# A change to a kernel

A Trainium2 kernel in raw Bass. Each change is traced through the code before it is run; then its result is given, and at the end why.

## The inputs

From the reference program:

~~~python
kernel_name = 'mk_gnn_resnorm_d2_gnn_r8_cd8d7b'
~~~

The reference program's inputs, by name, type and shape:

~~~text
x: float32 [1250, 1024]
src: int32 [40000]
dst: int32 [40000]
edge_type_2: int32 [40000]
L0_gnn_ln_weight: float32 [1024]
L0_gnn_W_rel: float32 [2, 1024, 286]
L0_gnn_W_root: float32 [1024, 286]
L0_gnn_conv_bias: float32 [286]
L0_gnn_wo_weight: float32 [286, 1024]
L1_gnn_ln_in_g: float32 [1024]
L1_gnn_ln_in_b: float32 [1024]
L1_gnn_W1: float32 [1024, 512]
L1_gnn_b1: float32 [512]
L1_gnn_W2: float32 [512, 256]
L1_gnn_b2: float32 [256]
L1_gnn_layer_Wa: float32 [3, 256, 256]
L1_gnn_layer_ba: float32 [3, 256]
L1_gnn_layer_Wb: float32 [3, 256, 256]
L1_gnn_layer_bb: float32 [3, 256]
L1_gnn_layer_ng: float32 [3, 256]
L1_gnn_layer_nb: float32 [3, 256]
L1_gnn_Wd1: float32 [256, 512]
L1_gnn_bd1: float32 [512]
L1_gnn_Wd2: float32 [512, 1024]
L1_gnn_bd2: float32 [1024]
L1_gnn_out_g: float32 [1024]
L1_gnn_out_b: float32 [1024]
~~~

## The kernel

This version passes the check below. Parts that the changes do not touch are left out, as marked.

~~~python
from contextlib import ExitStack
import concourse.bass as bass
from concourse import mybir
ALU = mybir.AluOpType
ACT = mybir.ActivationFunctionType
AX = mybir.AxisListType
F32 = mybir.dt.float32
F32R = mybir.dt.float32r
F16 = mybir.dt.float16
BF16 = mybir.dt.bfloat16
I32 = mybir.dt.int32
N, D, E = 1250, 1024, 40000
P = 125
T = N // P
PM = P // 16 * 16
KD = D // 128
R, F = 2, 286
FW = 3 * F
FH = FW // 2
FA = F // 2
YH = 2 * F + 4
FB = [128, 128, F - 256]
Q, QW = 4, D // 4
J = 4
H = 2
JH = J // H
LOW = 128
G = E // (P * J)
GP = G + 4
W = 11
NW = -(-N // W)
C = T * W
ND = N + 24
H1, HB, L = 512, 256, 3
K1, K2 = H1 // 128, HB // 128
SPAN = 16
ROUND = 1.5 * 2 ** 18
UG = KD + 1
PIECES = ((0, 1), (1, 2), (2, 4), (4, 6), (6, 8))
C0, CS = 374, 300
CH = [(0, 250), (250, 500), (750, 500)]
LAG = 3
CUT = 416
EPS0, EPS = 1e-6, 1e-5
def graph_kernel(nc, x, src, dst, typ, ln_w, w_rel, w_root, conv_b, wo, g_in, b_in, w1, b1, w2, b2,
                 wa, ba, wb, bb, ng, nb, wd1, bd1, wd2, bd2, g_out, b_out, out):
    with ExitStack() as ctx:
        top = [16512]
        def at(off, name, shape, dt):
            return nc.alloc_sbuf_tensor_at(name, shape, dt, offset=off)
        def size(shape, dt):
            n = 2 if dt in (F16, BF16) else 4
            for k in shape[1:]:
                n *= k
            return -(-n // 32) * 32
        def stack(base, items):
            got = []
            for name, shape, dt in items:
                got.append(at(base, name, shape, dt))
                base += size(shape, dt)
            return got, base
        (adj, ident, eps0, epsc, xt, bign, rs0, zero, rc), base = stack(top[0], [
            ("adj", [P, R, T, ND], F32R), ("ident", [128, 128], F32), ("eps0", [P, 1], F32),
            ("epsc", [P, 1], F32), ("xt", [P, D], F32), ("bign", [1, 2], I32), ("rs0", [P, 1], F32), ("zero", [P, 1], F32), ("rc", [P, 2, 2], F32)])
        y_base = base
        (y_hi, y_lo, y_root), base = stack(base, [
            ("y_hi", [P, T, YH], F32R), ("y_lo", [P, T, 2 * F], F32R), ("y_root", [P, T, F], F32)])
        lo_base = y_base + size([P, T, YH], F32R)
        y_f = at(lo_base, "y_f", [P, T, 2 * F], F32)
        (junk1,), end = stack(lo_base + 8 * 4 * 2 * F, [("junk1", [P, D], F32)])
        assert end <= base - size([P, T, F], F32)
        (src_i, dst_i, typ_i, e_code, e_mark, bounds, lnw8, iota_r), end = stack(base - size([P, T, F], F32), [
            (n, [G, J * P], d) for n, d in (("src_i", I32), ("dst_i", I32), ("typ_i", I32), ("e_code", F32), ("e_mark", F32))] + [
            ("bounds", [G, 2 * H], F32), ("lnw8", [KD, 128], F32), ("iota_r", [128, 128], F32)])
        assert end <= base
        (e_low, e_blk, gaps, ends), end = stack(lo_base + 4 * 4 * 2 * F, [
            ("e_low", [G, J * P], F32), ("e_blk", [G, J * P], F32), ("gaps", [1, 480], F32), ("ends", [1, 2, H * G], F32)])
        assert end <= lo_base + 8 * 4 * 2 * F
        p1 = base
        (w_all, xn, xnT, oh_low, oh_code, iota_c, iota_l, iota_i, edge, farC, codeF, lnw,
         mini, miniF, small1, signs), end1 = stack(p1, [
             ("w_all", [128, KD, FW], F32), ("xn", [P, D], F32), ("xnT", [128, KD, P], F32),
             ("oh_low", [P, 2, H, LOW, JH], BF16), ("oh_code", [P, 2, H, R * C, JH], BF16),
             ("iota_c", [P, R * C, JH], F16), ("iota_l", [P, LOW, JH], F16), ("iota_i", [128, 1], F32),
             ("edge", [P, 2, GP, J], F16), ("farC", [P, GP, J], F32),
             ("codeF", [P, GP, J], F16), ("lnw", [128, KD], F32),
             ("mini", [1, GP * H], I32), ("miniF", [1, GP * H], F32), ("small1", [P, 8], F32), ("signs", [1, 8], F32)])
        root_base = p1 - size([P, T, F], F32)
# ... lines 89 to 94 left out
        def x_of(v):
            return (xt, xn)[v]
        def x1(t):
            return x1_first[:, t] if t < 6 else x1_rest[:, t - 6] if t < 9 else xt[:]
# ... lines 99 to 103 left out
        (rT, wd1_s, wd2_s, nb_b, wb_s), end = stack(adj1, [
            ("rT", [128, K2, N], F32), ("wd1_s", [128, K2, H1], F32), ("wd2_s", [128, K1, D], F32),
            ("nb_b", [P, L, HB], F32), ("wb_s", [128, K2, HB], F32)])
        z_base = max(end, end3)
        (zT,), end = stack(z_base, [("zT", [128, K2, N], F32)])
        assert end <= adj1_end, (end, adj1_end)
        adj_x = at(top[0], "adj_x", [P, R, T, ND], F32)
        (dT, h3T, x_bo, s5, ot), end5 = stack(top[0], [
            ("dT", [128, K1, 2 * P], F32), ("h3T", [128, K2, 2 * P], F32), ("x_bo", [P, 2, D], F32),
            ("s5", [P, 2, D], F32), ("ot", [P, 2, D], F32)])
        assert end5 <= adj1
# ... lines 115 to 120 left out
        (w5, junk), end = stack(y_base + size([P, T, HB], F32) + size([128, K2, HB], F32) + size([128, K1, 2 * P], F32), [
            ("w5", [P, 2, D], F32), ("junk", [P, D], F32)])
        assert end <= end4
        (dT_odd,), end = stack(y_base + size([P, T, HB], F32) + size([128, K2, HB], F32), [("dT_odd", [128, K1, 2 * P], F32)])
# ... lines 125 to 131 left out
        pb = ctx.enter_context(nc.psum_tensor("banks", [128, 8, 512], F32))
        def sem(name):
            return ctx.enter_context(nc.semaphore(name))
        def tiled(a):
            return a.rearrange("(t p) d -> t p d", p=P)
# ... lines 137 to 146 left out
        lnw_ps, lnw_set, lows_ready, far_copied, far_ready, warm_set, bounds_ready, bounds_ps = (
            sem(n) for n in ("lnw_ps", "lnw_set", "lows_ready", "far_copied", "far_ready", "warm_set", "bounds_ready",
                             "bounds_ps"))
# ... lines 150 to 153 left out
        iotas, adj_zero, small_set = sem("iotas"), sem("adj_zero"), sem("small_set")
        adj_rest = sem("adj_rest")
        prep, edges_ready, edges_ps, codes_ready = (sem("prep"), sem("edges_ready"), sem("edges_ps"),
                                                    sem("codes_ready"))
        onehots, counts_mm, first_added, counts_free = (sem("onehots"), sem("counts_mm"), sem("first_added"),
                                                        sem("counts_free"))
# ... lines 160 to 162 left out
        s_codes, s_onehots, s_counts_mm, s_added = (sem("s_codes"), sem("s_onehots"),
                                                    sem("s_counts_mm"), sem("s_added"))
# ... lines 165 to 174 left out
        xh_ready, xhT_ps, hT_lo, hT_hi, r1_mm, r1_done, h_mm, h_done = (
            sem(n) for n in ("xh_ready", "xhT_ps", "hT_lo", "hT_hi", "r1_mm", "r1_done", "h_mm",
                             "h_done"))
        z_mm, z_lo, z_hi, wa_mm, r_lo, r_hi, wb_mm, z_b, z_stats, z_mv, z_sd, z_rstd = (
            sem(n) for n in ("z_mm", "z_lo", "z_hi", "wa_mm", "r_lo", "r_hi", "wb_mm", "z_b",
                             "z_stats", "z_mv", "z_sd", "z_rstd"))
        z_gain, z_bias = sem("z_gain"), sem("z_bias")
        hi_done, lo_done, adj_full = sem("hi_done"), sem("lo_done"), sem("adj_full")
        y_split, ones_set, crowd, big_ready, wide_set = (sem("y_split"), sem("ones_set"), sem("crowd"), sem("big_ready"),
                                                        sem("wide_set"))
# ... lines 185 to 188 left out
            sem(n) for n in ("o_gain", "o_res", "f_sq", "f_mv", "f_sd", "f_rstd", "f_shift", "f_done",
                             "xo_done"))
        tails_set = sem("tails_set")
        half_done, out_half = sem("half_done"), sem("out_half")
        half_mm, half_res, half_mean, half_sq, half_bias = (sem(n) for n in ("half_mm", "half_res", "half_mean", "half_sq",
                                                                            "half_bias"))
        out_done = [sem(f"out_done{u}") for u in range(2)]
        def window(b, q):
            return pb[0:P, b, q * R * C:(q + 1) * R * C].rearrange("p (r b w) -> p r b w", r=R, w=W)
        def wait_apart(eng, s, value):
            eng.wait_ge(s, 1)
            eng.wait_ge(s, value)
        block = ctx.enter_context(nc.Block())
        row_parts = (slice(0, PM), slice(PM, P))
        def load_w(eng, q):
            ks = slice(*PIECES[q])
            part = slice(ks.start * 128, ks.stop * 128)
            eng.dma_start(w_all[:, ks, 0:F], w_root[part].rearrange("(k p) f -> p k f", p=128)).then_inc(w_in[q], 16)
            for r in range(R):
                eng.dma_start(w_all[:, ks, (r + 1) * F:(r + 2) * F],
                              w_rel[r, part].rearrange("(k p) f -> p k f", p=128)).then_inc(w_in[q], 16)
        def zeros(n):
            return zero[:, 0:1].rearrange("p (a b) -> p a b", a=1).broadcast_to([P, T, n])
        @block.sync
        def _(sp):
            def load_x(t, v):
                for rows in row_parts:
                    sp.dma_start(x_of(v)[rows], x_t[t][rows]).then_inc(xs_in[v], 16)
            load_x(0, 0)
            sp.dma_start(lnw8[:], ln_w.rearrange("(k p) -> k p", p=128)).then_inc(lnw_in, 16)
            for q in range(len(PIECES)):
                load_w(sp, q)
# ... lines 221 to 344 left out
        def _(act):
            for s in (xnT_copied, y_copied, hT_lo, r1_done, d1_done):
                act.sem_inc(s, 1)
            def filled(r, cols, n):
                return act.activation(adj[:, r, :, cols], zeros(n), ACT.Copy)
            def squares(t, v):
                act.wait_ge(xs_in[v], 32)
                act.activation(junk1[:], x_of(v)[:], ACT.Square, accum_out=small1[:, v:v + 1]).then_inc(xn_sq, 1)
            def root_of(t, v):
                act.wait_ge(xn_sq, t + 1)
                act.activation(small1[:, 2 + v:3 + v], small1[:, v:v + 1], ACT.Sqrt, bias=eps0[:, 0:1],
                               scale=1.0 / D).then_inc(xn_sd, 1)
            def weigh(q):
                for i in range(4):
                    k = 4 * q + i
                    ins = act.activation(xnT[:, k], pb[:, 6 + q, i * P:(i + 1) * P], ACT.Copy,
                                         scale=lnw[:, k:k + 1])
                ins.then_inc(xnT_copied, 1)
            def evacuate(t, v):
                wait_apart(act, proj_mm, 1 + t * 2 + 2)
                act.wait_ge(xn_rstd, t + 1)
                root, hi = y_root[:, bass.ds(t, 1)], y_hi[:, bass.ds(t, 1)]
                root, hi = root.rearrange("p o f -> p (o f)"), hi.rearrange("p o f -> p (o f)")
                rstd = small1[:, 4 + v:5 + v]
                act.activation(root, pb[0:P, 2 + 2 * v, 0:F], ACT.Copy, scale=rstd)
                act.activation(hi[:, 2:2 + FA], pb[0:P, 2 + 2 * v, F:FH], ACT.Copy, scale=rstd)
                act.activation(hi[:, 2 + FA:2 + 2 * F], pb[0:P, 3 + 2 * v, 0:FH], ACT.Copy, scale=rstd)
                whole = y_f[:, bass.ds(t, 1)].rearrange("p o f -> p (o f)")
                act.activation(whole[:, 0:FA], pb[0:P, 2 + 2 * v, F:FH], ACT.Copy, scale=rstd)
                act.activation(whole[:, FA:2 * F], pb[0:P, 3 + 2 * v, 0:FH], ACT.Copy, scale=rstd).then_inc(y_copied, 1)
            def tile_of_1(t, v, uses, last, cleared=None):
                act.wait_ge(xnT_ps, t * 2 + 2)
                act.wait_ge(proj_mm, 1 + t * 2)
                weigh(1)
                if not last:
                    act.wait_ge(xs_in[1 - v], uses)
                    act.activation(junk1[:], x_of(1 - v)[:], ACT.Square,
                                   accum_out=small1[:, 1 - v:2 - v]).then_inc(xn_sq, 1)
                    act.wait_ge(xn_rstd, t)
                    root_of(t + 1, 1 - v)
                    act.wait_ge(xnT_ps, t * 2 + 3)
                    act.wait_ge(proj_mm, 1 + t * 2 + 1)
                    weigh(0)
                if cleared is not None:
                    filled(1 - v, bass.ds(cleared, CS), CS).then_inc(adj_rest, 1)
                evacuate(t, v)
            act.wait_ge(small_set, 1)
            act.activation(small1[:, 6:7], eps0[:, 0:1], ACT.Sqrt)
            for a, d, done in ((dst_i, dst, dst_in), (src_i, src, src_in), (typ_i, typ, typ_in)):
                act.dma_start(a[:], d.rearrange("(g e) -> g e", g=G)).then_inc(done, 16)
            act.wait_ge(lnw_ps, 1)
            act.copy(lnw[:], pb[:, 4, 480:480 + KD]).then_inc(lnw_set, 1)
            act.wait_ge(lnw_set, 1)
            act.wait_ge(xnT_ps, 1)
            weigh(0)
            act.wait_ge(xnT_ps, 2)
            weigh(1)
            squares(0, 0)
            root_of(0, 0)
            act.wait_ge(small_set, 3)
            filled(0, slice(0, C0), C0).then_inc(adj_zero, 1)
            act.wait_ge(codes_ready, 1)
            act.copy(farC[:, 0:G], pb[0:P, 1, 0:J * G].rearrange("p (j g) -> p g j", j=J)).then_inc(far_copied, 1)
            act.wait_ge(xnT_ps, 3)
            act.wait_ge(proj_mm, 1 + 1)
            weigh(0)
            squares(1, 1)
            root_of(1, 1)
            evacuate(0, 0)
            with act.Fori(0, T // 2 - 2) as i:
                tile_of_1(i * 2 + 1, 1, i * 32 + 64, False, i * CS + C0)
                tile_of_1(i * 2 + 2, 0, i * 32 + 64, False, i * CS + C0)
            for t in (T - 3, T - 2):
                tile_of_1(t, t % 2, 32 * ((t + 1) // 2) + 32, False)
            tile_of_1(T - 1, 1, None, True)
            def elu_parts_of(t):
                act.wait_ge(neg_part, t + 1)
                act.activation(ybuf[:, 2], ybuf[:, 1], ACT.Exp)
                act.activation(ybuf[:, 3], ybuf[:, 0], ACT.Relu).then_inc(elu_parts, 1)
            def turned(t, b=4):
                act.wait_ge(yT_ps, t + 1)
                act.wait_ge(wo_mm, 1 + Q * t)
                act.copy(yT[:, 0:2].rearrange("p k n -> p (k n)"), pb[:, b, 0:2 * P])
                act.copy(yT[:, 2], pb[:, b + 1, 0:P]).then_inc(yT_copied, 1)
            def first_sd(t):
                act.wait_ge(res_mv, t + 1)
# ... lines 431 to 597 left out
        def _(pe):
            for s in (proj_mm, wo_mm, r1_mm, h_mm, d1_mm, d2_mm,):
                pe.sem_inc(s, 1)
            def turn_edges(f, a):
                for j in range(J):
                    ins = pe.transpose(pb[0:P, f, j * G:(j + 1) * G], a[:, j * P:(j + 1) * P], ident[0:G, 0:G])
                return ins
            def count(b):
                for q in range(H):
                    for j in range(JH):
                        ins = pe.matmul(pb[:, b, q * R * C:(q + 1) * R * C], oh_low[:, b, q, :, j],
                                        oh_code[:, b, q, :, j], start=(j == 0), stop=(j == JH - 1))
                return ins
            def turn(q, v):
                for i in range(4):
                    k = 4 * q + i
                    ins = pe.transpose(pb[:, 6 + q, i * P:(i + 1) * P], x_of(v)[:, k * 128:(k + 1) * 128], ident[0:P, 0:P])
                ins.then_inc(xnT_ps, 1)
            def products(u, v):
                for n in range(2):
                    ins = pe.matmul(pb[0:P, 2 + 2 * v + n, 0:FH], xnT[:, u], w_all[:, u, n * FH:(n + 1) * FH],
                                    start=(u == 0), stop=(u == KD - 1))
                if u in (3, KD - 1):
                    ins.then_inc(proj_mm, 1)
            def tile_of_1(t, v, g0, odd, rows, uses):
                def row(r):
                    pe.wait_ge(onehots, g0 + r + 1)
                    pe.wait_ge(counts_free, g0 + r + 1)
                    count((odd + r) % 2).then_inc(counts_mm, 1)
                extra = rows - KD
                for u in range(KD):
                    row(u if u <= 4 else u + extra)
                    if u == 0:
                        pe.wait_ge(xnT_copied, 1 + t * 2)
                        turn(1, v)
                        pe.wait_ge(xnT_copied, 1 + t * 2 + 1)
                        pe.wait_ge(y_copied, t)
                    if u == 4:
                        pe.wait_ge(xnT_copied, 1 + t * 2 + 2)
                        if uses is not None:
                            pe.wait_ge(xs_in[1 - v], uses)
                            turn(0, 1 - v)
                        if extra:
                            row(5)
                    products(u, v)
# ... lines 643 to 655 left out
            for u in range(KD):
# ... lines 657 to 663 left out
                if u == 2:
                    pe.wait_ge(bounds_ready, 1)
                    for i in range(2 * H):
                        ins = pe.transpose(pb[0:1, 4 + i // H, i % H * G:(i % H + 1) * G], bounds[:, i:i + 1], ident[0:G, 0:G])
# ... lines 668 to 670 left out
                    turn_edges(0, e_low)
                if u == 5:
                    pe.wait_ge(edges_ready, 1)
                    turn_edges(1, e_code).then_inc(edges_ps, 1)
                if u == KD - 1:
                    pe.wait_ge(xs_in[1], 32)
                    turn(0, 1)
                products(u, 0)
            pe.wait_ge(codes_ready, 1)
            pe.wait_ge(far_copied, 1)
            with pe.Fori(0, T // 2 - 1) as i:
                tile_of_1(i * 2 + 1, 1, i * (2 * UG), 0, UG, i * 32 + 64)
                tile_of_1(i * 2 + 2, 0, i * (2 * UG) + UG, UG % 2, UG, i * 32 + 64)
# ... lines 684 to 717 left out
            def chunk_of_3(c, last, b0=4):
# ... lines 719 to 734 left out
                pe.wait_ge(w2_in, 16)
                pe.wait_ge(h_done, 1 + c * 2)
                for u in range(2):
                    for k in range(K1):
# ... lines 739 to 741 left out
            def relations(kind, a):
                for t in range(T):
                    if t >= 2:
                        pe.wait_ge(pre_elu, t - 1)
                    b = 2 * (t % 2)
                    for s in range(T):
                        if t > 0 and s == (T - 2 if t == 1 else T // 2):
                            turn_elu(t - 1)
                        if s == T - 1 and t == 0:
                            pe.wait_ge(y_split, 2 + T)
                        for r in range(R):
                            w0 = 2 * (1 - r)
# ... lines 754 to 763 left out
            pe.wait_ge(ones_set, 2)
            pe.wait_ge(y_split, 1 + T)
            with pe.If(big > 0):
                with pe.Fori(0, NW * G) as i:
                    pe.wait_ge(s_onehots, i + 1)
                    count(0).then_inc(s_counts_mm, 1)
                pe.wait_ge(adj_done, 1)
                relations(F32, adj_x)
            with pe.Else():
# ... lines 773 to 926 left out
                decode_2(c, 1, 1)
        @block.vector
        def _(dve):
            for s in (hT_hi, h_done, z_b, y_split, y_split, counts_free, counts_free, adj_rest, adj_rest):
                dve.sem_inc(s, 1)
            dve.memset(oh_code[:, 0], 0.0).then_inc(warm_set, 1)
            dve.memset(eps0[:], EPS0).then_inc(small_set, 1)
            dve.memset(epsc[:], EPS).then_inc(small_set, 1)
            dve.memset(zero[:], 0.0).then_inc(small_set, 1)
            dve.wait_ge(iotas, 2)
            dve.tensor_scalar(ident[:], iota_r[:], iota_i[:, 0:1], None, ALU.is_equal).then_inc(small_set, 1)
            dve.tensor_copy(iota_l[:], iota_r[0:P].rearrange("p (n o) -> p n o", o=1).broadcast_to([P, LOW, JH]))
            dve.memset(mini[:], 0)
            dve.memset(edge[:], 0.0)
            dve.memset(farC[:], 0.0).then_inc(prep, 1)
            dve.wait_ge(small_set, 4)
            dve.tensor_copy(adj[:, 1, :, 0:C0], zeros(C0)).then_inc(adj_zero, 1)
            dve.wait_ge(iotas, 3)
            dve.tensor_scalar(iota_c[:], iota_c[:], 1.0 / 32, None, ALU.mult)
            steps = [1]
            def step(ins):
                ins.then_inc(prep, 1)
                steps[0] += 1
                dve.wait_ge(prep, steps[0])
            def halves(a):
                return a[:].rearrange("g (q e) -> g q e", q=H)
            dve.wait_ge(dst_in, 16)
            dve.tensor_reduce(bounds[:, 0:H], halves(dst_i), AX.X, ALU.min)
            dve.tensor_reduce(bounds[:, H:2 * H], halves(dst_i), AX.X, ALU.max).then_inc(bounds_ready, 1)
            dve.wait_ge(src_in, 16)
            step(dve.tensor_scalar(e_blk[:], src_i[:], -float(P // 2), 1.0 / (32 * P), ALU.add, ALU.mult))
            step(dve.tensor_scalar(e_blk[:], e_blk[:], ROUND, None, ALU.add))
            step(dve.tensor_scalar(e_blk[:], e_blk[:], -ROUND, None, ALU.add))
            dve.scalar_tensor_tensor(e_low[:], e_blk[:], -float(32 * P), src_i[:], ALU.mult, ALU.add).then_inc(lows_ready, 1)
            dve.wait_ge(typ_in, 16)
            step(dve.scalar_tensor_tensor(e_mark[:], typ_i[:], 0.5, e_blk[:], ALU.mult, ALU.add))
            for q in range(H):
                part = slice(q * JH * P, (q + 1) * JH * P)
                ins = dve.scalar_tensor_tensor(e_code[:, part], dst_i[:, part], bounds[:, q:q + 1], e_mark[:, part],
                                               ALU.subtract, ALU.add)
            ins.then_inc(edges_ready, 1)
            dve.wait_ge(xn_sd, 1)
# ... lines 969 to 974 left out
            crowds = [0]
            def sift(ins):
                ins.then_inc(crowd, 1)
                crowds[0] += 1
                dve.wait_ge(crowd, crowds[0])
            NG = G * H
            NS = NG - SPAN
            dve.memset(gaps[0:1, NG - 1:NG], 0.0)
            dve.tensor_tensor(gaps[0:1, 0:NG - 1], ends[0:1, 0, 1:NG], ends[0:1, 0, 0:NG - 1], ALU.subtract)
            dve.scalar_tensor_tensor(gaps[0:1, NG:NG + NS], ends[0:1, 0, SPAN:NG], -float(W), ends[0:1, 0, 0:NS], ALU.add, ALU.subtract)
            dve.scalar_tensor_tensor(gaps[0:1, 2 * NG + NS:2 * NG + NS + 3], iota_r[0:1, 7:20:6], 50.0,
                                     ends[0:1, 0, 4 * UG - 1:12 * UG:4 * UG], ALU.mult, ALU.subtract)
            sift(dve.scalar_tensor_tensor(gaps[0:1, NG + NS:2 * NG + NS], ends[0:1, 0], float(W - 1), ends[0:1, 1], ALU.add, ALU.subtract))
            sift(dve.tensor_reduce(signs[0:1, 0:1], gaps[0:1, 0:2 * NG + NS + 3], AX.X, ALU.min))
            dve.tensor_scalar(bign[0:1, 1:2], signs[0:1, 0:1], 0.0, None, ALU.is_ge)
            dve.tensor_scalar(bign[0:1, 0:1], signs[0:1, 0:1], 0.0, None, ALU.is_lt).then_inc(big_ready, 1)
            dve.wait_ge(edges_ps, 1)
            dve.tensor_copy(edge[:, 0, 0:G], pb[0:P, 0, 0:J * G].rearrange("p (j g) -> p g j", j=J))
            dve.tensor_copy(edge[:, 1, 0:G], pb[0:P, 1, 0:J * G].rearrange("p (j g) -> p g j", j=J)).then_inc(codes_ready, 1)
            dve.wait_ge(codes_ready, 1)
            def spread_out(a, g, n):
                return a[:, bass.ds(g, 1)].rearrange("p o (q j) -> p (o q) j", q=H).rearrange(
                    "p q (o j) -> p q o j", o=1).broadcast_to([P, H, n, JH])
            def both(a, n):
                return a[:].rearrange("p (o n) j -> p o n j", o=1).broadcast_to([P, H, n, JH])
            def lows(g, b):
                return dve.tensor_tensor(oh_low[:, b], both(iota_l, LOW), spread_out(edge[:, 0], g, LOW), ALU.is_equal)
            def codes(g, b, code):
                return dve.tensor_tensor(oh_code[:, b], both(iota_c, R * C), spread_out(code, g, R * C), ALU.is_equal)
            for g in range(2):
                lows(g, g)
                codes(g, g, edge[:, 1]).then_inc(onehots, 1)
            dve.wait_ge(adj_zero, 2)
            def bases(g):
                return nc.values_load_multi_w_load_instructions(
                    mini[0:1, bass.ds(g * H, H)], engines=[mybir.EngineType.DVE], min_val=0, max_val=N,
                    skip_runtime_bounds_check_because="the least dst of a half row, and every dst is a node")[1]
            def place(base, b, q, placed, done):
                if placed:
                    cols = adj[:, :, :, bass.ds(base[q], W)]
                    dve.tensor_tensor(cols, cols, window(b, q), ALU.add).then_inc(done, 1)
                else:
                    dve.sem_inc(done, 1)
            def tile_of_1(t, v, g0, odd, rows, placed):
                base = bases(g0)
                for u in range(rows):
                    if u == 5:
                        dve.wait_ge(y_copied, t)
                        dve.wait_ge(xn_sd, t + 1)
                        dve.reciprocal(small1[:, 4 + v:5 + v], small1[:, 2 + v:3 + v]).then_inc(xn_rstd, 1)
                    g, b = g0 + u, (odd + u) % 2
                    dve.wait_ge(counts_mm, g + 1)
                    dve.wait_ge(counts_free, g + 2)
                    place(base, b, 0, placed, first_added)
                    more = rows == UG or u + 2 < rows
                    if more:
                        lows(g + 2, b)
                    dve.wait_ge(first_added, g + 1)
                    place(base, b, 1, placed, counts_free)
                    if more:
                        codes(g + 2, b, edge[:, 1]).then_inc(onehots, 1)
                    if u + 1 < rows:
                        base = bases(g + 1)
            def counted(placed):
                with dve.Fori(0, T // 2 - 1) as i:
                    dve.wait_ge(adj_rest, i * 2 + 2)
                    tile_of_1(i * 2 + 1, 1, i * (2 * UG), 0, UG, placed)
                    tile_of_1(i * 2 + 2, 0, i * (2 * UG) + UG, UG % 2, UG, placed)
                tile_of_1(T - 1, 1, (T - 2) * UG, 0, G - (T - 2) * UG, placed)
            def far_counted():
                dve.wait_ge(counts_free, G + 2)
                dve.wait_ge(onehots, G)
                dve.wait_ge(far_copied, 1)
                dve.tensor_scalar(farC[:], farC[:], float(W), None, ALU.add).then_inc(far_ready, 1)
                dve.tensor_scalar(miniF[:], mini[:], -float(W), None, ALU.add).then_inc(far_ready, 1)
                dve.wait_ge(far_ready, 2)
                with dve.Fori(1, NW + 1) as w:
                    dve.tensor_scalar(farC[:], farC[:], -float(W), None, ALU.add).then_inc(s_codes, 1)
                    dve.tensor_scalar(miniF[:], miniF[:], float(W), float(N), ALU.add, ALU.min).then_inc(s_codes, 1)
                    dve.wait_ge(s_codes, w * 4 - 2)
                    dve.tensor_copy(codeF[:], farC[:]).then_inc(s_codes, 1)
                    dve.tensor_copy(mini[:], miniF[:]).then_inc(s_codes, 1)
                    with dve.Fori(0, G) as g:
                        dve.wait_ge(s_codes, w * 4)
                        lows(g, 0)
                        codes(g, 0, codeF).then_inc(s_onehots, 1)
                        dve.wait_ge(s_counts_mm, w * G - G + g + 1)
                        base = bases(g)
                        for q in range(H):
                            cols = adj_x[:, :, :, bass.ds(base[q], W)]
                            dve.tensor_tensor(cols, cols, window(0, q), ALU.add).then_inc(s_added, 1)
                            dve.wait_ge(s_added, (w * G - G + g) * H + q + 1)
            def after_counts():
                dve.memset(small1[:, 7:8], 0.0).then_inc(adj_done, 1)
                dve.wait_ge(cb_in, 16)
                dve.wait_ge(y_copied, 1 + T)
                dve.memset(tails[:], 0.0).then_inc(tails_set, 1)
                dve.wait_ge(tails_set, 1)
# ... lines 1073 to 1153 left out
            def into_encoder():
# ... lines 1155 to 1167 left out
                first_h(0)
                dve.memset(rs0[:], 0.0).then_inc(adj_full, 1)
            dve.wait_ge(big_ready, 1)
            fine = dve.value_load(bign[0:1, 1:2], min_val=0, max_val=1)
# ... lines 1172 to 1175 left out
                into_encoder()
            with dve.Else():
                counted(False)
                dve.wait_ge(adj_rest, 2 * (T // 2 - 1))
                dve.memset(adj_x[:], 0.0).then_inc(wide_set, 1)
                dve.wait_ge(wide_set, 1)
                far_counted()
# ... lines 1183 to 1313 left out
_INS = ['x', 'src', 'dst', 'edge_type_2', 'L0_gnn_ln_weight', 'L0_gnn_W_rel', 'L0_gnn_W_root',
# ... lines 1315 to 1318 left out
def kernel(**inputs):
# ... lines 1320 to 1325 left out
    for name in _INS:
        a = _np.ascontiguousarray(inputs[name])
        arrays[f"in_{name}"] = a
        args.append(nc.dram_tensor(f"in_{name}", a.shape, _mybir.dt.from_np(a.dtype), kind="ExternalInput").ap())
    out = nc.dram_tensor("out_x", (N, D), F32, kind="ExternalOutput").ap()
# ... lines 1331 to 1334 left out
~~~

## The check

Each version is built for the chip and then run in the instruction-level simulator with its race detector on. The run must end, and the outputs must be finite and agree with the reference within bounds. A version can fail by a data race, a semaphore race, a deadlock, NaN or inf, wrong values, a read of memory that it has not written, or a refusal by the build. The simulator fills memory that was never written with NaN and refuses most reads of bytes that still belong to an earlier tile. The race detector takes semaphore waits and drains, with what follows from them, as order. Queue order serves between TensorE's matmuls and transposes, except in the row-tile case below; on another engine it does not order a compute instruction's write after an earlier compute instruction's read, whatever the distance. It also counts as data races, when nothing orders them, two engines on one PSUM bank and 32-partition quadrant, reads included; two matmuls from different row tiles of one tiling mode into one bank and quadrant; and two Pool instructions in which different Q7 cores both read or both write the same 16 partitions, the cores being counted from each operand's start partition. A wait on an engine's compute instruction covers its earlier compute instructions. Most reads of SBUF or PSUM bytes last written under another tensor's name are refused, padding included.

## Change 1, to the kernel above

~~~diff
--- before.py
+++ after.py
@@ -9,6 +9,7 @@
 F16 = mybir.dt.float16
 BF16 = mybir.dt.bfloat16
 I32 = mybir.dt.int32
+U8 = mybir.dt.uint8
 N, D, E = 1250, 1024, 40000
 P = 125
 T = N // P
@@ -33,7 +34,10 @@
 ND = N + 24
 H1, HB, L = 512, 256, 3
 K1, K2 = H1 // 128, HB // 128
-SPAN = 16
+SECOND = 256.0
+UNITS = float(2 ** 23)
+DONE = 2 * P
+FAR = 1e6
 ROUND = 1.5 * 2 ** 18
 UG = KD + 1
 PIECES = ((0, 1), (1, 2), (2, 4), (4, 6), (6, 8))
@@ -59,9 +63,9 @@
                 got.append(at(base, name, shape, dt))
                 base += size(shape, dt)
             return got, base
-        (adj, ident, eps0, epsc, xt, bign, rs0, zero, rc), base = stack(top[0], [
+        (adj, ident, eps0, epsc, xt, bign, rs0, zero, rc, units), base = stack(top[0], [
             ("adj", [P, R, T, ND], F32R), ("ident", [128, 128], F32), ("eps0", [P, 1], F32),
-            ("epsc", [P, 1], F32), ("xt", [P, D], F32), ("bign", [1, 2], I32), ("rs0", [P, 1], F32), ("zero", [P, 1], F32), ("rc", [P, 2, 2], F32)])
+            ("epsc", [P, 1], F32), ("xt", [P, D], F32), ("bign", [1, 2], I32), ("rs0", [P, 1], F32), ("zero", [P, 1], F32), ("rc", [P, 2, 2], F32), ("units", [P, 1], F32)])
         y_base = base
         (y_hi, y_lo, y_root), base = stack(base, [
             ("y_hi", [P, T, YH], F32R), ("y_lo", [P, T, 2 * F], F32R), ("y_root", [P, T, F], F32)])
@@ -69,20 +73,21 @@
         y_f = at(lo_base, "y_f", [P, T, 2 * F], F32)
         (junk1,), end = stack(lo_base + 8 * 4 * 2 * F, [("junk1", [P, D], F32)])
         assert end <= base - size([P, T, F], F32)
-        (src_i, dst_i, typ_i, e_code, e_mark, bounds, lnw8, iota_r), end = stack(base - size([P, T, F], F32), [
-            (n, [G, J * P], d) for n, d in (("src_i", I32), ("dst_i", I32), ("typ_i", I32), ("e_code", F32), ("e_mark", F32))] + [
-            ("bounds", [G, 2 * H], F32), ("lnw8", [KD, 128], F32), ("iota_r", [128, 128], F32)])
+        (src_i, dst_i, typ_i, e_code, e_val, bounds, fourths, tests, lnw8, iota_r), end = stack(base - size([P, T, F], F32), [
+            (n, [G, J * P], d) for n, d in (("src_i", I32), ("dst_i", I32), ("typ_i", I32), ("e_code", F32), ("e_val", F32))] + [
+            ("bounds", [G, 2 * H], F32), ("fourths", [G, 2, J], F32), ("tests", [G, 2 * J + 1], F32), ("lnw8", [KD, 128], F32), ("iota_r", [128, 128], F32)])
         assert end <= base
         (e_low, e_blk, gaps, ends), end = stack(lo_base + 4 * 4 * 2 * F, [
             ("e_low", [G, J * P], F32), ("e_blk", [G, J * P], F32), ("gaps", [1, 480], F32), ("ends", [1, 2, H * G], F32)])
         assert end <= lo_base + 8 * 4 * 2 * F
         p1 = base
-        (w_all, xn, xnT, oh_low, oh_code, iota_c, iota_l, iota_i, edge, farC, codeF, lnw,
+        (w_all, xn, xnT, oh_low, oh_code, oh_both, iota_c, iota_m, iota_l, iota_i, edge, value, farC, codeF, lnw,
          mini, miniF, small1, signs), end1 = stack(p1, [
              ("w_all", [128, KD, FW], F32), ("xn", [P, D], F32), ("xnT", [128, KD, P], F32),
-             ("oh_low", [P, 2, H, LOW, JH], BF16), ("oh_code", [P, 2, H, R * C, JH], BF16),
-             ("iota_c", [P, R * C, JH], F16), ("iota_l", [P, LOW, JH], F16), ("iota_i", [128, 1], F32),
-             ("edge", [P, 2, GP, J], F16), ("farC", [P, GP, J], F32),
+             ("oh_low", [P, 2, H, LOW, JH], BF16), ("oh_code", [P, 1, H, R * C, JH], BF16),
+             ("oh_both", [P, 2, H, C, JH], BF16),
+             ("iota_c", [P, R * C, JH], F16), ("iota_m", [P, C, JH], F16), ("iota_l", [P, LOW, JH], F16), ("iota_i", [128, 1], F32),
+             ("edge", [P, 2, GP, J], F16), ("value", [P, GP, J], F16), ("farC", [P, GP, J], F32),
              ("codeF", [P, GP, J], F16), ("lnw", [128, KD], F32),
              ("mini", [1, GP * H], I32), ("miniF", [1, GP * H], F32), ("small1", [P, 8], F32), ("signs", [1, 8], F32)])
         root_base = p1 - size([P, T, F], F32)
@@ -108,6 +113,8 @@
         (zT,), end = stack(z_base, [("zT", [128, K2, N], F32)])
         assert end <= adj1_end, (end, adj1_end)
         adj_x = at(top[0], "adj_x", [P, R, T, ND], F32)
+        cnt = at(top[0], "cnt", [P, T, ND], F32)
+        digits = at(top[0], "digits", [P, T, ND, 4], U8)
         (dT, h3T, x_bo, s5, ot), end5 = stack(top[0], [
             ("dT", [128, K1, 2 * P], F32), ("h3T", [128, K2, 2 * P], F32), ("x_bo", [P, 2, D], F32),
             ("s5", [P, 2, D], F32), ("ot", [P, 2, D], F32)])
@@ -189,11 +196,14 @@
             sem(n) for n in ("o_gain", "o_res", "f_sq", "f_mv", "f_sd", "f_rstd", "f_shift", "f_done",
                              "xo_done"))
         tails_set = sem("tails_set")
+        second_set, parted, codes_set = sem("second_set"), sem("parted"), sem("codes_set")
         half_done, out_half = sem("half_done"), sem("out_half")
         half_mm, half_res, half_mean, half_sq, half_bias = (sem(n) for n in ("half_mm", "half_res", "half_mean", "half_sq",
                                                                             "half_bias"))
         out_done = [sem(f"out_done{u}") for u in range(2)]
         def window(b, q):
+            return pb[0:P, b, q * C:(q + 1) * C].rearrange("p (b w) -> p b w", w=W)
+        def far_window(b, q):
             return pb[0:P, b, q * R * C:(q + 1) * R * C].rearrange("p (r b w) -> p r b w", r=R, w=W)
         def wait_apart(eng, s, value):
             eng.wait_ge(s, 1)
@@ -207,8 +217,8 @@
             for r in range(R):
                 eng.dma_start(w_all[:, ks, (r + 1) * F:(r + 2) * F],
                               w_rel[r, part].rearrange("(k p) f -> p k f", p=128)).then_inc(w_in[q], 16)
-        def zeros(n):
-            return zero[:, 0:1].rearrange("p (a b) -> p a b", a=1).broadcast_to([P, T, n])
+        def empty(n):
+            return units[:, 0:1].rearrange("p (a b) -> p a b", a=1).broadcast_to([P, T, n])
         @block.sync
         def _(sp):
             def load_x(t, v):
@@ -345,8 +355,14 @@
         def _(act):
             for s in (xnT_copied, y_copied, hT_lo, r1_done, d1_done):
                 act.sem_inc(s, 1)
-            def filled(r, cols, n):
-                return act.activation(adj[:, r, :, cols], zeros(n), ACT.Copy)
+            def filled(cols, n):
+                return act.activation(cnt[:, :, cols], empty(n), ACT.Copy)
+            def part(k, cols):
+                act.activation(adj[:, 1, :, cols], digits[:, :, cols, 1:2].rearrange("p t n o -> p t (n o)"),
+                               ACT.Copy).then_inc(second_set, 1)
+                act.wait_ge(second_set, k + 1)
+                act.activation(adj[:, 0, :, cols], digits[:, :, cols, 0:1].rearrange("p t n o -> p t (n o)"),
+                               ACT.Copy).then_inc(parted, 1)
             def squares(t, v):
                 act.wait_ge(xs_in[v], 32)
                 act.activation(junk1[:], x_of(v)[:], ACT.Square, accum_out=small1[:, v:v + 1]).then_inc(xn_sq, 1)
@@ -372,7 +388,7 @@
                 whole = y_f[:, bass.ds(t, 1)].rearrange("p o f -> p (o f)")
                 act.activation(whole[:, 0:FA], pb[0:P, 2 + 2 * v, F:FH], ACT.Copy, scale=rstd)
                 act.activation(whole[:, FA:2 * F], pb[0:P, 3 + 2 * v, 0:FH], ACT.Copy, scale=rstd).then_inc(y_copied, 1)
-            def tile_of_1(t, v, uses, last, cleared=None):
+            def tile_of_1(t, v, uses, last, cleared=None, complete=None):
                 act.wait_ge(xnT_ps, t * 2 + 2)
                 act.wait_ge(proj_mm, 1 + t * 2)
                 weigh(1)
@@ -386,9 +402,12 @@
                     act.wait_ge(proj_mm, 1 + t * 2 + 1)
                     weigh(0)
                 if cleared is not None:
-                    filled(1 - v, bass.ds(cleared, CS), CS).then_inc(adj_rest, 1)
+                    filled(bass.ds(cleared, CS), CS).then_inc(adj_rest, 1)
+                if complete is not None:
+                    act.wait_ge(counts_free, complete * (2 * UG) + 2 * UG + 2)
+                    part(complete, bass.ds(complete * DONE, DONE))
                 evacuate(t, v)
-            act.wait_ge(small_set, 1)
+            act.wait_ge(small_set, 3)
             act.activation(small1[:, 6:7], eps0[:, 0:1], ACT.Sqrt)
             for a, d, done in ((dst_i, dst, dst_in), (src_i, src, src_in), (typ_i, typ, typ_in)):
                 act.dma_start(a[:], d.rearrange("(g e) -> g e", g=G)).then_inc(done, 16)
@@ -401,9 +420,8 @@
             weigh(1)
             squares(0, 0)
             root_of(0, 0)
-            act.wait_ge(small_set, 3)
-            filled(0, slice(0, C0), C0).then_inc(adj_zero, 1)
-            act.wait_ge(codes_ready, 1)
+            act.wait_ge(edges_ps, 1)
+            act.copy(value[:, 0:G], pb[0:P, 4, 160:160 + J * G].rearrange("p (j g) -> p g j", j=J)).then_inc(far_copied, 1)
             act.copy(farC[:, 0:G], pb[0:P, 1, 0:J * G].rearrange("p (j g) -> p g j", j=J)).then_inc(far_copied, 1)
             act.wait_ge(xnT_ps, 3)
             act.wait_ge(proj_mm, 1 + 1)
@@ -411,12 +429,16 @@
             squares(1, 1)
             root_of(1, 1)
             evacuate(0, 0)
-            with act.Fori(0, T // 2 - 2) as i:
+            tile_of_1(1, 1, 64, False, C0)
+            tile_of_1(2, 0, 64, False)
+            with act.Fori(1, T // 2 - 2) as i:
                 tile_of_1(i * 2 + 1, 1, i * 32 + 64, False, i * CS + C0)
-                tile_of_1(i * 2 + 2, 0, i * 32 + 64, False, i * CS + C0)
-            for t in (T - 3, T - 2):
-                tile_of_1(t, t % 2, 32 * ((t + 1) // 2) + 32, False)
-            tile_of_1(T - 1, 1, None, True)
+                tile_of_1(i * 2 + 2, 0, i * 32 + 64, False, None, i - 1)
+            tile_of_1(T - 3, 1, 32 * (T // 2 - 1) + 32, False)
+            tile_of_1(T - 2, 0, 32 * (T // 2 - 1) + 32, False, None, T // 2 - 3)
+            tile_of_1(T - 1, 1, None, True, None, T // 2 - 2)
+            act.wait_ge(counts_free, G + 2)
+            part(T // 2 - 1, slice(N - DONE, N))
             def elu_parts_of(t):
                 act.wait_ge(neg_part, t + 1)
                 act.activation(ybuf[:, 2], ybuf[:, 1], ACT.Exp)
@@ -598,11 +620,17 @@
         def _(pe):
             for s in (proj_mm, wo_mm, r1_mm, h_mm, d1_mm, d2_mm,):
                 pe.sem_inc(s, 1)
-            def turn_edges(f, a):
+            def turn_edges(f, a, c0=0):
                 for j in range(J):
-                    ins = pe.transpose(pb[0:P, f, j * G:(j + 1) * G], a[:, j * P:(j + 1) * P], ident[0:G, 0:G])
+                    ins = pe.transpose(pb[0:P, f, c0 + j * G:c0 + (j + 1) * G], a[:, j * P:(j + 1) * P], ident[0:G, 0:G])
                 return ins
             def count(b):
+                for q in range(H):
+                    for j in range(JH):
+                        ins = pe.matmul(pb[:, b, q * C:(q + 1) * C], oh_low[:, b, q, :, j],
+                                        oh_both[:, b, q, :, j], start=(j == 0), stop=(j == JH - 1))
+                return ins
+            def far_count(b):
                 for q in range(H):
                     for j in range(JH):
                         ins = pe.matmul(pb[:, b, q * R * C:(q + 1) * R * C], oh_low[:, b, q, :, j],
@@ -671,13 +699,15 @@
                     turn_edges(0, e_low)
                 if u == 5:
                     pe.wait_ge(edges_ready, 1)
+                    pe.wait_ge(prep, 9)
+                    turn_edges(4, e_val, 160)
                     turn_edges(1, e_code).then_inc(edges_ps, 1)
                 if u == KD - 1:
                     pe.wait_ge(xs_in[1], 32)
                     turn(0, 1)
                 products(u, 0)
             pe.wait_ge(codes_ready, 1)
-            pe.wait_ge(far_copied, 1)
+            pe.wait_ge(far_copied, 2)
             with pe.Fori(0, T // 2 - 1) as i:
                 tile_of_1(i * 2 + 1, 1, i * (2 * UG), 0, UG, i * 32 + 64)
                 tile_of_1(i * 2 + 2, 0, i * (2 * UG) + UG, UG % 2, UG, i * 32 + 64)
@@ -743,6 +773,8 @@
                 for t in range(T):
                     if t >= 2:
                         pe.wait_ge(pre_elu, t - 1)
+                    if t % 2 == 0:
+                        pe.wait_ge(parted, t // 2 + 1)
                     b = 2 * (t % 2)
                     for s in range(T):
                         if t > 0 and s == (T - 2 if t == 1 else T // 2):
@@ -766,7 +798,7 @@
             with pe.If(big > 0):
                 with pe.Fori(0, NW * G) as i:
                     pe.wait_ge(s_onehots, i + 1)
-                    count(0).then_inc(s_counts_mm, 1)
+                    far_count(0).then_inc(s_counts_mm, 1)
                 pe.wait_ge(adj_done, 1)
                 relations(F32, adj_x)
             with pe.Else():
@@ -927,42 +959,54 @@
                 decode_2(c, 1, 1)
         @block.vector
         def _(dve):
-            for s in (hT_hi, h_done, z_b, y_split, y_split, counts_free, counts_free, adj_rest, adj_rest):
+            for s in (hT_hi, h_done, z_b, y_split, y_split, counts_free, counts_free, adj_rest):
                 dve.sem_inc(s, 1)
             dve.memset(oh_code[:, 0], 0.0).then_inc(warm_set, 1)
             dve.memset(eps0[:], EPS0).then_inc(small_set, 1)
             dve.memset(epsc[:], EPS).then_inc(small_set, 1)
+            dve.memset(units[:], UNITS)
             dve.memset(zero[:], 0.0).then_inc(small_set, 1)
             dve.wait_ge(iotas, 2)
             dve.tensor_scalar(ident[:], iota_r[:], iota_i[:, 0:1], None, ALU.is_equal).then_inc(small_set, 1)
             dve.tensor_copy(iota_l[:], iota_r[0:P].rearrange("p (n o) -> p n o", o=1).broadcast_to([P, LOW, JH]))
             dve.memset(mini[:], 0)
             dve.memset(edge[:], 0.0)
+            dve.memset(value[:], 0.0)
             dve.memset(farC[:], 0.0).then_inc(prep, 1)
             dve.wait_ge(small_set, 4)
-            dve.tensor_copy(adj[:, 1, :, 0:C0], zeros(C0)).then_inc(adj_zero, 1)
+            dve.memset(cnt[:, :, 0:C0], UNITS).then_inc(adj_zero, 1)
             dve.wait_ge(iotas, 3)
+            dve.tensor_scalar(iota_m[:], iota_c[:, 0:C], 1.0 / 32, None, ALU.mult).then_inc(iotas, 1)
+            dve.wait_ge(iotas, 4)
             dve.tensor_scalar(iota_c[:], iota_c[:], 1.0 / 32, None, ALU.mult)
             steps = [1]
             def step(ins):
                 ins.then_inc(prep, 1)
                 steps[0] += 1
                 dve.wait_ge(prep, steps[0])
-            def halves(a):
-                return a[:].rearrange("g (q e) -> g q e", q=H)
+            dst_4 = dst_i[:].rearrange("g (j e) -> g j e", j=J)
+            low_4, high_4 = fourths[:, 0], fourths[:, 1]
             dve.wait_ge(dst_in, 16)
-            dve.tensor_reduce(bounds[:, 0:H], halves(dst_i), AX.X, ALU.min)
-            dve.tensor_reduce(bounds[:, H:2 * H], halves(dst_i), AX.X, ALU.max).then_inc(bounds_ready, 1)
+            dve.tensor_reduce(low_4, dst_4, AX.X, ALU.min)
+            step(dve.tensor_reduce(high_4, dst_4, AX.X, ALU.max))
+            dve.tensor_tensor(bounds[:, 0:H], low_4[:, 0:J:2], low_4[:, 1:J:2], ALU.min)
+            dve.tensor_tensor(tests[:, 0:J], high_4, low_4, ALU.subtract)
+            dve.tensor_tensor(tests[:, J + H:2 * J], high_4[:, 0:J:2], high_4[:, 1:J:2], ALU.max)
+            step(dve.scalar_tensor_tensor(tests[:, J:J + H], low_4[:, 1:J:2], 1.0, high_4[:, 0:J:2], ALU.add, ALU.subtract))
+            step(dve.tensor_reduce(tests[:, 2 * J:2 * J + 1], tests[:, 0:J + H], AX.X, ALU.min))
+            step(dve.tensor_scalar(tests[:, 2 * J:2 * J + 1], tests[:, 2 * J:2 * J + 1], 1.0, FAR, ALU.is_lt, ALU.mult))
+            dve.tensor_scalar(bounds[:, H:2 * H], tests[:, J + H:2 * J], tests[:, 2 * J:2 * J + 1], None,
+                              ALU.add).then_inc(bounds_ready, 1)
             dve.wait_ge(src_in, 16)
             step(dve.tensor_scalar(e_blk[:], src_i[:], -float(P // 2), 1.0 / (32 * P), ALU.add, ALU.mult))
             step(dve.tensor_scalar(e_blk[:], e_blk[:], ROUND, None, ALU.add))
             step(dve.tensor_scalar(e_blk[:], e_blk[:], -ROUND, None, ALU.add))
             dve.scalar_tensor_tensor(e_low[:], e_blk[:], -float(32 * P), src_i[:], ALU.mult, ALU.add).then_inc(lows_ready, 1)
             dve.wait_ge(typ_in, 16)
-            step(dve.scalar_tensor_tensor(e_mark[:], typ_i[:], 0.5, e_blk[:], ALU.mult, ALU.add))
+            dve.tensor_scalar(e_val[:], typ_i[:], SECOND - 1.0, 1.0, ALU.mult, ALU.add)
             for q in range(H):
                 part = slice(q * JH * P, (q + 1) * JH * P)
-                ins = dve.scalar_tensor_tensor(e_code[:, part], dst_i[:, part], bounds[:, q:q + 1], e_mark[:, part],
+                ins = dve.scalar_tensor_tensor(e_code[:, part], dst_i[:, part], bounds[:, q:q + 1], e_blk[:, part],
                                                ALU.subtract, ALU.add)
             ins.then_inc(edges_ready, 1)
             dve.wait_ge(xn_sd, 1)
@@ -978,14 +1022,14 @@
                 crowds[0] += 1
                 dve.wait_ge(crowd, crowds[0])
             NG = G * H
-            NS = NG - SPAN
             dve.memset(gaps[0:1, NG - 1:NG], 0.0)
-            dve.tensor_tensor(gaps[0:1, 0:NG - 1], ends[0:1, 0, 1:NG], ends[0:1, 0, 0:NG - 1], ALU.subtract)
-            dve.scalar_tensor_tensor(gaps[0:1, NG:NG + NS], ends[0:1, 0, SPAN:NG], -float(W), ends[0:1, 0, 0:NS], ALU.add, ALU.subtract)
-            dve.scalar_tensor_tensor(gaps[0:1, 2 * NG + NS:2 * NG + NS + 3], iota_r[0:1, 7:20:6], 50.0,
+            dve.tensor_tensor(gaps[0:1, 0:NG - 1], ends[0:1, 0, 1:NG], ends[0:1, 1, 0:NG - 1], ALU.subtract)
+            dve.scalar_tensor_tensor(gaps[0:1, 2 * NG:2 * NG + 3], iota_r[0:1, 7:20:6], 50.0,
                                      ends[0:1, 0, 4 * UG - 1:12 * UG:4 * UG], ALU.mult, ALU.subtract)
-            sift(dve.scalar_tensor_tensor(gaps[0:1, NG + NS:2 * NG + NS], ends[0:1, 0], float(W - 1), ends[0:1, 1], ALU.add, ALU.subtract))
-            sift(dve.tensor_reduce(signs[0:1, 0:1], gaps[0:1, 0:2 * NG + NS + 3], AX.X, ALU.min))
+            dve.scalar_tensor_tensor(gaps[0:1, 2 * NG + 3:2 * NG + 7], iota_r[0:1, 5:21:5], -50.0,
+                                     ends[0:1, 0, 4 * UG:16 * UG + 1:4 * UG], ALU.mult, ALU.add)
+            sift(dve.scalar_tensor_tensor(gaps[0:1, NG:2 * NG], ends[0:1, 0], float(W - 1), ends[0:1, 1], ALU.add, ALU.subtract))
+            sift(dve.tensor_reduce(signs[0:1, 0:1], gaps[0:1, 0:2 * NG + 7], AX.X, ALU.min))
             dve.tensor_scalar(bign[0:1, 1:2], signs[0:1, 0:1], 0.0, None, ALU.is_ge)
             dve.tensor_scalar(bign[0:1, 0:1], signs[0:1, 0:1], 0.0, None, ALU.is_lt).then_inc(big_ready, 1)
             dve.wait_ge(edges_ps, 1)
@@ -999,19 +1043,26 @@
                 return a[:].rearrange("p (o n) j -> p o n j", o=1).broadcast_to([P, H, n, JH])
             def lows(g, b):
                 return dve.tensor_tensor(oh_low[:, b], both(iota_l, LOW), spread_out(edge[:, 0], g, LOW), ALU.is_equal)
-            def codes(g, b, code):
-                return dve.tensor_tensor(oh_code[:, b], both(iota_c, R * C), spread_out(code, g, R * C), ALU.is_equal)
+            def far_codes(g, b):
+                return dve.tensor_tensor(oh_code[:, b], both(iota_c, R * C), spread_out(codeF, g, R * C), ALU.is_equal)
+            def codes(g, b):
+                return dve.tensor_tensor(oh_both[:, b], both(iota_m, C), spread_out(edge[:, 1], g, C), ALU.is_equal)
+            def weighed_codes(g, b):
+                dve.wait_ge(codes_set, g + 1)
+                return dve.tensor_tensor(oh_both[:, b], oh_both[:, b], spread_out(value, g, C), ALU.mult)
+            dve.wait_ge(far_copied, 1)
             for g in range(2):
+                codes(g, g).then_inc(codes_set, 1)
                 lows(g, g)
-                codes(g, g, edge[:, 1]).then_inc(onehots, 1)
-            dve.wait_ge(adj_zero, 2)
+                weighed_codes(g, g).then_inc(onehots, 1)
+            dve.wait_ge(adj_zero, 1)
             def bases(g):
                 return nc.values_load_multi_w_load_instructions(
                     mini[0:1, bass.ds(g * H, H)], engines=[mybir.EngineType.DVE], min_val=0, max_val=N,
                     skip_runtime_bounds_check_because="the least dst of a half row, and every dst is a node")[1]
             def place(base, b, q, placed, done):
                 if placed:
-                    cols = adj[:, :, :, bass.ds(base[q], W)]
+                    cols = cnt[:, :, bass.ds(base[q], W)]
                     dve.tensor_tensor(cols, cols, window(b, q), ALU.add).then_inc(done, 1)
                 else:
                     dve.sem_inc(done, 1)
@@ -1028,25 +1079,28 @@
                     place(base, b, 0, placed, first_added)
                     more = rows == UG or u + 2 < rows
                     if more:
+                        codes(g + 2, b).then_inc(codes_set, 1)
                         lows(g + 2, b)
                     dve.wait_ge(first_added, g + 1)
                     place(base, b, 1, placed, counts_free)
                     if more:
-                        codes(g + 2, b, edge[:, 1]).then_inc(onehots, 1)
+                        weighed_codes(g + 2, b).then_inc(onehots, 1)
                     if u + 1 < rows:
                         base = bases(g + 1)
             def counted(placed):
                 with dve.Fori(0, T // 2 - 1) as i:
-                    dve.wait_ge(adj_rest, i * 2 + 2)
+                    dve.wait_ge(adj_rest, i + 1)
                     tile_of_1(i * 2 + 1, 1, i * (2 * UG), 0, UG, placed)
                     tile_of_1(i * 2 + 2, 0, i * (2 * UG) + UG, UG % 2, UG, placed)
                 tile_of_1(T - 1, 1, (T - 2) * UG, 0, G - (T - 2) * UG, placed)
             def far_counted():
                 dve.wait_ge(counts_free, G + 2)
                 dve.wait_ge(onehots, G)
-                dve.wait_ge(far_copied, 1)
-                dve.tensor_scalar(farC[:], farC[:], float(W), None, ALU.add).then_inc(far_ready, 1)
-                dve.tensor_scalar(miniF[:], mini[:], -float(W), None, ALU.add).then_inc(far_ready, 1)
+                dve.wait_ge(far_copied, 2)
+                dve.tensor_scalar(miniF[:], mini[:], -float(W), None, ALU.add)
+                dve.tensor_scalar(value[:], value[:], 1.0, 0.5, ALU.is_gt, ALU.mult).then_inc(far_ready, 1)
+                dve.wait_ge(far_ready, 1)
+                dve.scalar_tensor_tensor(farC[:], farC[:], float(W), value[:], ALU.add, ALU.add).then_inc(far_ready, 1)
                 dve.wait_ge(far_ready, 2)
                 with dve.Fori(1, NW + 1) as w:
                     dve.tensor_scalar(farC[:], farC[:], -float(W), None, ALU.add).then_inc(s_codes, 1)
@@ -1057,12 +1111,12 @@
                     with dve.Fori(0, G) as g:
                         dve.wait_ge(s_codes, w * 4)
                         lows(g, 0)
-                        codes(g, 0, codeF).then_inc(s_onehots, 1)
+                        far_codes(g, 0).then_inc(s_onehots, 1)
                         dve.wait_ge(s_counts_mm, w * G - G + g + 1)
                         base = bases(g)
                         for q in range(H):
                             cols = adj_x[:, :, :, bass.ds(base[q], W)]
-                            dve.tensor_tensor(cols, cols, window(0, q), ALU.add).then_inc(s_added, 1)
+                            dve.tensor_tensor(cols, cols, far_window(0, q), ALU.add).then_inc(s_added, 1)
                             dve.wait_ge(s_added, (w * G - G + g) * H + q + 1)
             def after_counts():
                 dve.memset(small1[:, 7:8], 0.0).then_inc(adj_done, 1)
@@ -1176,7 +1230,8 @@
                 into_encoder()
             with dve.Else():
                 counted(False)
-                dve.wait_ge(adj_rest, 2 * (T // 2 - 1))
+                dve.wait_ge(adj_rest, T // 2 - 1)
+                dve.wait_ge(parted, T // 2)
                 dve.memset(adj_x[:], 0.0).then_inc(wide_set, 1)
                 dve.wait_ge(wide_set, 1)
                 far_counted()
~~~

### Trace

1. The diff in order.
- Constants: `U8`, `SECOND`, `UNITS`, `DONE`, `FAR`; `SPAN` goes.
- SBUF: adds `units`, `e_val` (for `e_mark`), `fourths`, `tests`, `oh_both`, `iota_m`, `value`; `oh_code` shrinks to one slot.
- Aliases `cnt` and `digits` at `top[0]`, over `adj`.
- Semaphores `second_set`, `parted`, `codes_set`; `window` now spans C columns, with `far_window` for the wide path; `zeros` becomes `empty`.
- ACT: `filled` writes `cnt`; `part` decodes bytes into `adj`; the wait on `codes_ready` goes; `value` is copied from bank 4, then `farC` from bank 1; the tile loop is partly unrolled.
- PE: `turn_edges(4, e_val, 160)` after `prep` 9; `count` reads `oh_both`; `far_copied` 2; `relations` waits on `parted`.
- DVE: one preset of `adj_rest` fewer, new bounds tests, new gap tests, `codes`/`weighed_codes`, and the wide path.

2. Space, first the y_root overlay: `size([P, T, F], F32)` is 11440 rounded to 11456. Five edge arrays take 10000, `bounds` 32, `fourths` 32, `tests` 36 rounded to 64, `lnw8` 512, `iota_r` 512, which makes 11152. It fits. The first phase: 16512 + 101920 + 512 + 64 + 4096 + 96 + 32 + 32 = 123264; y buffers 23040 + 22880 + 11456 give 180640; `w_all` 27456, `xn` 4096, `xnT` 4000 give 216192; one-hots 2048 + 896 + 1760 give 220896; iotas 896 + 448 + 512 + 32 give 222784; `edge` 1344, `value` 672, `farC` 1344, `codeF` 672, `lnw` 32, `mini` and `miniF` 1344, the last two 64 give 228256. The partition has 229376, so 1120 bytes remain.

3. Is `units` ready for ACT? `dve.memset(units[:], UNITS)` stands before the third `small_set` increment, and ACT starts with `act.wait_ge(small_set, 3)`. A wait on an engine's compute instruction covers its earlier compute instructions, so the fill is ordered.

4. Can `pe.wait_ge(prep, 9)` be met? The `farC` memset gives 1. Steps then give 2 (`high_4`), 3, 4, 5 (the tests), 6, 7, 8 (`e_blk`). The ninth must come from lines 969 to 974, left out. `steps` starts at 1, and one step for `ends` would make exactly 9; those lines are unseen. If that step is the read of banks 4 and 5, the wait also keeps PE's new write to bank 4 behind it.

5. Columns of bank 4: `bounds` transposes use 0:160, `e_val` 160:480 (J*G = 320), `lnw` 480:488. They are disjoint. ACT's `lnw` copy precedes the `xnT` evacuation that PE needs, so it is over before the `e_val` transposes.

6. The reads after `edges_ps`. DVE runs `dve.wait_ge(edges_ps, 1)`, then copies `edge[:, 0, 0:G]` from bank 0 and `edge[:, 1, 0:G]` from `pb[0:P, 1, 0:J * G]`, incrementing `codes_ready` on the latter. ACT now runs `act.wait_ge(edges_ps, 1)`, reads bank 4 into `value`, then reads `pb[0:P, 1, 0:J * G]` into `farC`. Both engines read bank 1, partitions 0 to 124, in all four quadrants.

7. Does anything order these two reads of bank 1? Before the change ACT had `act.wait_ge(codes_ready, 1)` in front of the `farC` copy, so it followed DVE's read. That wait is removed and ACT has no other between `edges_ps` and the copy. In the other direction, DVE's `dve.wait_ge(far_copied, 1)` comes after its bank 1 read, and value 1 is met by the bank 4 copy alone. PE's waits on `codes_ready` and `far_copied` 2 order PE only. The Trainium skill's page on PSUM says that ScalarE and VectorE reads of one bank and quadrant collide, reads against reads included, and the check counts this pair. The reads stay unordered on every schedule.

8. Bank 4 itself: DVE's `ends` read is earlier on its queue than its `edge` copies; ACT reads `value` after `edges_ps`, which PE posts only after `prep` 9. Whether that covers DVE's read rests on unseen lines.

9. The one-hot chain: `codes(g, g).then_inc(codes_set, 1)`, then `weighed_codes` waits for g+1. For g = 0 it waits for 1, for g = 1 for 2; in the loop g+2 waits for g+3, matching the increments. The rewrite of `oh_both[:, b]` follows `counts_mm` g+1, so PE has finished with the slot. `value` is covered by `far_copied` 1, its zero padding by the `prep` chain before the transposes.

10. Fills: `adj_rest` is preset to 1, and ACT fills at 374, 674, 974, ending at 1274, so it reaches 4. DVE's trips i = 0..3 wait for 1..4. The first trip needs columns 0:374 only, written by DVE with `adj_zero`.

11. Decoding: `complete` takes 0 in tile 4, 1 in tile 6, 2 in tile 8, 3 in tile 9, then 4 after the loop. Waits on `counts_free` are 20, 38, 56, 74, then 82. DVE reaches 20 after tiles 1 and 2, and 82 after 80 groups on top of two presets. No cycle appears. `parted` reaches 5 and `relations` asks for at most t // 2 + 1 = 5.

12. Do the decoded columns still get additions? The new gap test requires the start of group 4·UG·k at or above 250k, and with the ordering test later windows start no lower, so `cnt` columns below 250k are finished. On the narrow path this closes. The byte reads have another question: `digits` reads bytes that ACT and DVE wrote as `cnt`, under another name. The check says that such a read is refused. It would come first in tile 4, well after the bank 1 reads of tile 0.

13. Ranking. The ACT `farC` copy against the DVE `edge[:, 1]` copy on bank 1 is unordered on every schedule and occurs during tile 0. The read of `digits` under another name is a second possible failure, but it comes later in the run. The forecast is a data race through the PSUM bank conflict on bank 1.

Verdict before the run: it fails with a data race (chance of passing: 4 in 100).

### Result

The version failed with a data race.

~~~text
PsumBankConflict: PSUM bank conflict (core 0): Activation READ(banks) and the earlier DVE READ(banks) both use PSUM bank 1, partitions 0-31, and nothing orders them: the earlier instruction is DVE instruction #43 and engine Activation is only synchronized with DVE instructions through #33.
Prior Instruction I-4208 : DVE TensorCopy out=[dt.float16@edge_88_set+336:[[672, 125], [1, 320]]] in=[dt.float32@banks_set+512:[[4096, 125], [1, 80], [80, 4]]]  update:S[codes_ready]++1
Current Instruction I-527 : ACT TensorCopy out=[dt.float32@farC_90_set:[[336, 125], [1, 320]]] in=[dt.float32@banks_set+512:[[4096, 125], [1, 80], [80, 4]]]  update:S[far_copied]++1
~~~

## Why change 1 failed

Another version passed the same check. Against the failing version:

~~~diff
--- before.py
+++ after.py
@@ -114,7 +114,7 @@
         assert end <= adj1_end, (end, adj1_end)
         adj_x = at(top[0], "adj_x", [P, R, T, ND], F32)
         cnt = at(top[0], "cnt", [P, T, ND], F32)
-        digits = at(top[0], "digits", [P, T, ND, 4], U8)
+        digits = cnt[:].bitcast(U8).rearrange("p t (n b) -> p t n b", b=4)
         (dT, h3T, x_bo, s5, ot), end5 = stack(top[0], [
             ("dT", [128, K1, 2 * P], F32), ("h3T", [128, K2, 2 * P], F32), ("x_bo", [P, 2, D], F32),
             ("s5", [P, 2, D], F32), ("ot", [P, 2, D], F32)])
@@ -422,6 +422,7 @@
             root_of(0, 0)
             act.wait_ge(edges_ps, 1)
             act.copy(value[:, 0:G], pb[0:P, 4, 160:160 + J * G].rearrange("p (j g) -> p g j", j=J)).then_inc(far_copied, 1)
+            act.wait_ge(codes_ready, 1)
             act.copy(farC[:, 0:G], pb[0:P, 1, 0:J * G].rearrange("p (j g) -> p g j", j=J)).then_inc(far_copied, 1)
             act.wait_ge(xnT_ps, 3)
             act.wait_ge(proj_mm, 1 + 1)
~~~

Both engines read PSUM bank 1. DVE copies `edge[:, 1, 0:G]` from `pb[0:P, 1, 0:J * G]` and then increments `codes_ready` (I-4208). ACT copies the same 320 columns into `farC` (I-527).

In the passing kernel `act.wait_ge(codes_ready, 1)` stood before the `farC` copy. The change puts `act.wait_ge(edges_ps, 1)` there. That only shows that PE's transposes are done and, through PE's own waits, that DVE has come as far as #33. The DVE read is #43.

`dve.wait_ge(far_copied, 1)` comes after that read and is already met by the bank 4 copy, so it orders nothing here.

The rule comes from the check and from the PSUM page of the Trainium skill: two engines on one bank and 32-partition quadrant conflict, reads included.

The repair's `act.wait_ge(codes_ready, 1)` between the `value` and `farC` copies restores the order and cures the fault. DVE reaches that increment without waiting on `far_copied`, so no cycle follows. The replaced `digits` line does not bear on this message.

A chip would be harmed if the reads overlap. The page measures ScalarE and VectorE reads of one bank and quadrant raising `PSUM_COLLISION`, mostly with wrong data. Overlap is likely here, since each engine makes one other copy after `edges_ps` first. This is not run on a chip.

The trace in hindsight. The forecast was right. Step 7 decided it, by setting the removed `codes_ready` wait against the reads found in step 6.

Step 2 is false in "one-hots 2048 + 896 + 1760 give 220896" and "1120 bytes remain". `oh_code` and `oh_both` take 1760 bytes each, giving 221760, then 223648 and 229120, so at most 256 bytes remain and it still fits. Its "Five edge arrays take 10000" and "which makes 11152" are false too: `size` rounds each 2000-byte array to 2016, which gives 10080 and a total of 11232, still within 11456.

Step 12 is false in "the start of group 4·UG·k": `ends` is indexed by half rows, so 36k is the start of group 18k, which is 2·UG·k.

Steps 4 and 8 rested on left-out lines. The repair leaves those waits and passes, which settles them for the simulator. The second fault named, `digits` under its own name, is absent from the passing version, which views `cnt` by bitcast. Its refusal is not run.

To carry over. When a wait is swapped for an earlier one in front of a PSUM read on ScalarE or VectorE, check whether the old wait also kept that read apart from the other engine's read of the same bank and quadrant.
